# A change to a kernel

A Trainium2 kernel in raw Bass. Each change is traced through the code before it is run; then its result is given, and at the end why.

## The inputs

From the reference program:

~~~python
kernel_name = 'mk_prb_d1_jaxref_r4_a6d52a'
~~~

The reference program's inputs, by name, type and shape:

~~~text
L0_attn_x: float32 [1, 4096, 256]
L0_attn_Wq: float32 [256, 256]
L0_attn_bq: float32 [256]
L0_attn_Wk: float32 [256, 256]
L0_attn_bk: float32 [256]
L0_attn_Wv: float32 [256, 256]
L0_attn_bv: float32 [256]
L0_attn_Wo: float32 [256, 256]
L0_attn_bo: float32 [256]
L0_attn_gamma: float32 [256]
L0_attn_beta: float32 [256]
L0_attn_W1: float32 [256, 1024]
L0_attn_b1: float32 [1024]
L0_attn_W2: float32 [1024, 256]
L0_attn_b2: float32 [256]
L0_ffn_gate_w: float32 [8, 256]
L0_ffn_gate_b: float32 [8]
L0_ffn_up_w: float32 [8, 816, 256]
L0_ffn_up_b: float32 [8, 816]
L0_ffn_gp_w: float32 [8, 816, 256]
L0_ffn_gp_b: float32 [8, 816]
L0_ffn_down_w: float32 [8, 256, 816]
L0_ffn_down_b: float32 [8, 256]
~~~

## The kernel

This version passes the check below. Parts that the changes do not touch are left out, as marked.

~~~python
import concourse.bass as bass
from concourse import mybir
from collections import namedtuple
from contextlib import ExitStack
import numpy as np
F32, F32R = mybir.dt.float32, mybir.dt.float32r
I32, U32 = mybir.dt.int32, mybir.dt.uint32
ALU, ACT, AX = mybir.AluOpType, mybir.ActivationFunctionType, mybir.AxisListType
ds = bass.ds
P = 128
S, D, H, DH, WIN = 4096, 256, 8, 32, 64
KC = D // P
F1 = 4 * D
FC1 = F1 // P
E, F = 8, 816
NT = S // P
GT = 4
FILLS = 6
GN = GT * P
NG = S // GN
# ... lines 21 to 25 left out
BT = 2 * P
NF = 2 * S // BT
NS = (2 * S + E * (P - 1)) // P - 2 * NF
NB = NF + NS
SLOTS = NF * BT + NS * P
REC = D + 2
FCH = 7
FR = F - (FCH - 1) * P
# ... lines 34 to 36 left out
DWW = FCH * D
ROWS_AT = 4
DV = 4
GA = 3
# ... lines 41 to 44 left out
C_ID, C_TRI, C_ONE, C_REV, C_TOK, C_BLK = 0, P, 2 * P, 3 * P, 3 * P + E, 3 * P + E + NT
C_EPS = C_BLK + NB
# ... lines 47 to 73 left out
SEGMENTS = dict(lead=LEAD, first=FIRST, mid=TURN, last=LAST, tail=TAIL)
assert all(len(uses) % 2 == 0 for uses in SEGMENTS.values())
Turn = namedtuple("Turn", "seg g f")
LEADING, OPENING, CLOSING, TRAILING = Turn("lead", 0, 0), Turn("first", 0, 0), Turn("last", NG - 1, NG - 2), Turn("tail", NG, NG - 1)
def uses_before(turn, count):
# ... lines 79 to 83 left out
    if turn.seg == "tail":
        return lead + opening + (NG - 2) * middle + count(LAST)
# ... lines 86 to 94 left out
def turned_rows(turn, n):
    return 1 - n, t_count(1 - n, turn.g * GT + GT, 1 if turn.seg == "last" else 2, turn)
# ... lines 97 to 102 left out
def program(nc, x, wq, wk, wv, wo, w1, w2, gate, rows, cols, gu_rec, dw_rec, bi_rec, const, out):
    xt_dram = nc.dram_tensor("xt_dram", (KC, P, PADROWS), F32, kind="Internal").ap().rearrange("k p s -> p k s")
    xs_dram = nc.dram_tensor("xs_dram", (SLOTS, REC), F32, kind="Internal").ap()
    with ExitStack() as ctx:
        def sems(names):
            return [ctx.enter_context(nc.semaphore(n)) for n in names.split()]
        def phase():
            stack = ExitStack()
            def tile(name, shape, dtype=F32):
                return stack.enter_context(nc.sbuf_tensor(name, [P, *shape] if isinstance(shape, list) else shape, dtype))
# ... lines 113 to 118 left out
        ident, eps = cst[:, C_ID:C_ID + P], cst[:, C_EPS:C_EPS + 1]
        xn = tile("xn", [NT, D])
        blk_e = tile("blk_e", (1, 2 * NB), I32)
# ... lines 122 to 159 left out
        rb, fold = tile("rb", [NB, E]), tile("fold", [NT, E])
        rbs, new = tile("rbs", [NB]), tile("new", [NB])
# ... lines 162 to 176 left out
        third, tile = phase()
        raw_gu = tile("raw_gu", [2, GUW])
        xr = tile("xr", [2, 2, REC])
        raw_dw = tile("raw_dw", [2, DWW])
        bias = tile("bias", [2, BIW])
# ... lines 182 to 188 stand in the diff
        kept, dest = tile("kept", [4], U32), tile("dest", [4], U32)
        kept_w, wgt = tile("kept_w", [2, 2]), tile("wgt", [2, 2])
        third.close()
        const_loaded, small_loaded, zrec_ready, xs_filled, pads_filled = sems("const_loaded small_loaded zrec_ready xs_filled pads_filled")
        late_loaded, sd_warm, xw_zero, first_hi = sems("late_loaded sd_warm xw_zero first_hi")
        wraw_loaded = sems("wraw_loaded_0 wraw_loaded_1 wraw_loaded_2 wraw_loaded_3 wraw_loaded_4")
        wraw_hi, wraw_split = sems("wraw_hi wraw_split")
        xg_loaded = sems(" ".join(f"xg_loaded_{g}" for g in range(NG)))
        xt_stored = sems("xt_stored_0 xt_stored_1 xt_stored_2 xt_stored_3")
        stats6, stats_ready, sd_ready, rstd_ready, shift_ready, xn_ready = sems("stats6 stats_ready sd_ready rstd_ready shift_ready xn_ready")
        xt_full, gate_zero, gate_full, lt_copied, logits_full = sems("xt_full gate_zero gate_full lt_copied logits_full")
        xt_copied = sems("xt_copied_0 xt_copied_1")
        route, route_exp, weights_ready, slots_ready, counts_kept, rank_ready, jump_ready, slot_step = sems("route route_exp weights_ready slots_ready counts_kept rank_ready jump_ready slot_step")
        staged, = sems("staged")
        scattered = sems("scattered_0 scattered_1")
        win_loaded, xw_hi, xw_split, xres_loaded = sems("win_loaded xw_hi xw_split xres_loaded")
        m_full, m_free = sems("m_full_0 m_full_1"), sems("m_free_0 m_free_1")
        m_hi, = sems("m_hi")
        s_full, masked = sems("s_full masked")
        t_full, t_free = sems("t_full_0 t_full_1"), sems("t_free_0 t_free_1")
        k_kept, v_kept = sems("k_kept v_kept")
        nbq_ready, probs_ready, share_kept, share_ready = sems("nbq_ready probs_ready share_kept share_ready")
        bo_ready, xb_ready, ln6, ln_stats, ln_sd, ln_rstd, scaled, x2_ready, x2_half, x2_summed = sems(
            "bo_ready xb_ready ln6 ln_stats ln_sd ln_rstd scaled x2_ready x2_half x2_summed")
# ... lines 213 to 218 stand in the diff
        y_sent = sems("y_sent_0 y_sent_1")
        out_stored, = sems("out_stored")
        x_g = x.rearrange("(g t p) d -> g p t d", t=GT, p=P)
        out_g = out.rearrange("(g t p) d -> g p t d", t=GT, p=P)
        DENSE = [(wq, wq_s, KC, D), (wk, wk_s, KC, D), (wv, wv_s, KC, D), (w1, w1_s, KC, F1), (w2, w2_s, FC1, D)]
        passed = dict(zip((mybir.EngineType.SP, mybir.EngineType.Pool, mybir.EngineType.DVE), sems("passed_sp passed_pool passed_dve")))
# ... lines 225 to 230 left out
        def wait_first_done(eng):
            for stored in xt_stored:
                eng.wait_ge(stored, 16 * (NG // GH))
# ... lines 234 to 249 left out
        def ring(c):
            return c % 3 if c < FCH - 1 else 3
        def before(b, c):
            n = FCH * b + (c - 2 if 3 <= c < FCH - 1 else c - 3 if c < 3 else 0)
            return None if isinstance(b, int) and n <= 0 else n
        def settle(eng):
            eng.sem_inc(passed[eng.engine])
        def through(b, p, n):
            return (b - p) * (n // 2) + n
        def blocks_of(eng, body):
            body(0, 0)
            body(1, 1)
            with eng.Fori(0, (NF - 4) // 2) as i:
                body(i * 2 + 2, 0)
                body(i * 2 + 3, 1)
            for b in range(NF - 2, NB):
                body(b, b % 2)
        def tiles_of(b):
            return 1 if isinstance(b, int) and b >= NF else 2
        def sent_by(b, p):
            return 16 * sum(tiles_of(n) for n in range(p, b, 2))
        def gu_cols(c):
            return slice(c * GUC, (c + 1) * GUC if c < FCH - 1 else GUW)
        def turns_of(eng, turn):
            turn(OPENING)
            with eng.Fori(0, NG - 2) as f:
# ... lines 276 to 279 left out
        def _(sp):
# ... lines 281 to 292 left out
            def fill_pad():
                sp.wait_ge(zrec_ready, 2)
                sp.dma_start(xt_dram[:, :, WIN + S:PADROWS], zrec[:, 0:KC * WIN].rearrange("p (k s) -> p k s", k=KC)).then_inc(pads_filled, 16)
            def store_xt(g):
                wait_copied(sp, g + 1)
                sp.dma_start(xt_dram[:, :, WIN + g * GN:WIN + (g + 1) * GN], xt[:, g % GH]).then_inc(xt_stored[g % GH], 16)
            def fill(n):
                tiles = SLOTS // P
                first, last = n * tiles // FILLS, (n + 1) * tiles // FILLS
                sp.dma_start(xs_dram.rearrange("(n p) c -> p n c", p=P)[:, first:last, :],
                             across(zrec[:, :], [P, last - first, REC])).then_inc(xs_filled, 16)
# ... lines 304 to 314 left out
            for g in range(GH, NG):
# ... lines 316 to 322 left out
            for g in range(GH + 1, NG):
# ... lines 324 to 330 left out
            def load_record(dst, records, b, loaded):
                e = sp.value_load(blk_e[0:1, ds(b, 1)], min_val=0, max_val=E - 1)
                new = sp.value_load(blk_e[0:1, ds(b + NB, 1)], min_val=0, max_val=1)
# ... lines 334 to 339 left out
            def load_rows_of(b, p, wait=True):
# ... lines 341 to 345 left out
                if tiles_of(b) == 2:
                    sp.dma_start(xr[:, p], xs_dram[ds(b * BT, BT), :].rearrange("(t p) c -> p t c", p=P)).then_inc(xr_loaded[p], 16)
                else:
                    sp.dma_start(xr[:, p, 0], xs_dram[ds((b + NF) * P, P), :]).then_inc(xr_loaded[p], 16)
            def load_dw(b, p, wait=True):
                if wait:
                    sp.wait_ge(dw_split, (b - 1) * DV)
                    settle(sp)
                    sp.wait_ge(dw_split_pool, (b - 1) * (FCH - DV))
                settle(sp)
                e = sp.value_load(blk_e[0:1, ds(b, 1)], min_val=0, max_val=E - 1)
                new = sp.value_load(blk_e[0:1, ds(b + NB, 1)], min_val=0, max_val=1)
                whole, tail = slice(0, DWW - D), slice(DWW - D, DWW)
                for at, of, cs in ((slice(0, P), slice(0, P), whole), (slice(0, WIN), slice(0, WIN), tail), (slice(WIN, P), slice(0, WIN), tail)):
                    sp.dma_start(raw_dw[at, p, cs], dw_rec[ds(e, 1), of, cs].rearrange("o p w -> p (o w)"), cond=new).then_inc(dw_loaded[p], 16)
            def load_bias(b, p, wait=True):
# ... lines 362 to 364 left out
                load_record(bias[:, p], bi_rec, b, bi_loaded[p])
# ... lines 366 to 373 left out
            with sp.Fori(0, NG - 3) as f:
# ... lines 375 to 378 left out
            turn(Turn("mid", NG - 2, NG - 3))
            b, n = late_value(Turn("mid", NG - 2, NG - 3), GT)
# ... lines 381 to 386 left out
            sp.wait_ge(m_full[b], n + 1)
            for k in range(2):
                sp.wait_ge(scattered[k], 16 * NT)
            sp.wait_ge(xs_filled, 16 * FILLS)
            for b in range(2):
# ... lines 392 to 400 stand in the diff
            load_gu(2, 0)
            load_rows_of(2, 0)
            load_bias(2, 0)
            def load_block(b, p):
                load_gu(b, p)
                load_dw(b - 1, 1 - p)
                load_rows_of(b, p)
                load_bias(b, p)
            with sp.Fori(0, (NF - 4) // 2) as i:
                load_block(i * 2 + 3, 1)
                load_block(i * 2 + 4, 0)
            for b in range(NF - 1, NB):
                load_block(b, b % 2)
            load_dw(NB - 1, (NB - 1) % 2)
            for p in range(2):
                sp.wait_ge(y_sent[p], sent_by(NB, p))
            sp.wait_ge(out_stored, 16 * NG)
        @block.gpsimd
        def _(pool):
# ... lines 420 to 431 left out
            def split_window(g, cs):
                pool.wait_ge(win_loaded, g * 16)
                settle(pool)
                nc.gpsimd.tensor_copy(xw_h[:, :, cs], xwin[:, :, cs]).then_inc(xw_hi, 1)
                pool.wait_ge(xw_hi, g + 1)
                nc.gpsimd.tensor_tensor(xw_l[:, :, cs], xwin[:, :, cs], xw_h[:, :, cs].bitcast(F32), ALU.subtract).then_inc(xw_split, 1)
            def split_first_window():
                pool.wait_ge(zrec_ready, 2)
                for part in (xw_h, xw_l):
                    nc.gpsimd.tensor_copy(part[:, :, 0:WIN], zrec[:, 0:KC * WIN].rearrange("p (k s) -> p k s", k=KC)).then_inc(xw_zero, 1)
                for g, to, of in ((0, slice(WIN, WIN + GN), slice(0, GN)), (1, slice(WIN + GN, WN), slice(0, WIN))):
# ... lines 443 to 446 left out
                    for k in range(KC):
                        ins = nc.gpsimd.tensor_tensor(xw_l[:, k, to], xt[:, g, k, of], xw_h[:, k, to].bitcast(F32), ALU.subtract)
# ... lines 449 to 451 left out
            def split_dense(n):
# ... lines 453 to 456 left out
                pieces = [slice(at, at + GN) for at in range(0, chunks * width, GN)]
                for cs in pieces:
                    ins = nc.gpsimd.tensor_copy(hi[:, cs], w[:, cs])
                ins.then_inc(wraw_hi, 1)
                pool.wait_ge(wraw_hi, n + 1)
                for cs in pieces:
                    ins = nc.gpsimd.tensor_tensor(lo[:, cs], w[:, cs], hi[:, cs].bitcast(F32), ALU.subtract)
# ... lines 464 to 484 left out
            split_window(1, slice(WIN, WN))
# ... lines 486 to 498 left out
            follow(nc.gpsimd.tensor_tensor(rt[11][:, :, :], src[:, :, :], rt[5][:, :, :], ALU.subtract))
# ... lines 500 to 524 left out
            def residual(g):
                pool.wait_ge(xres_loaded, g * 16 + 16)
                for j in range(GT):
# ... lines 528 to 530 left out
                    nc.gpsimd.tensor_tensor(xres[:, j, :], xres[:, j, :], b2_b, ALU.add).then_inc(x2_summed, 1)
            pool.wait_ge(xs_filled, 16 * FILLS)
            pool.wait_ge(weights_ready, 1)
            with pool.Fori(0, NG - 2) as g:
# ... lines 535 to 540 left out
                split_window(g + 2, slice(WIN, WN))
                settle(pool)
            scatter(NG - 2)
            residual(NG - 2)
            add_bias(NG - 1)
            scatter(NG - 1)
            residual(NG - 1)
            wait_dense_done(pool)
            def keep_meta(b, p):
                pool.wait_ge(xr_loaded[p], through(b, p, 16))
                settle(pool)
                n = tiles_of(b)
                nc.gpsimd.tensor_copy(kept[:, 2 * p:2 * p + n], xr[:, p, 0:n, D].bitcast(U32)).then_inc(y_kept, 1)
                nc.gpsimd.tensor_copy(kept_w[:, p, 0:n], xr[:, p, 0:n, D + 1]).then_inc(y_kept, 1)
            def use_meta(b, p):
                pool.wait_ge(y_kept, b * 2 + 2)
                settle(pool)
                if not isinstance(b, int) or b >= 2:
                    pool.wait_ge(y_sent[p], sent_by(b, p) if isinstance(b, int) else (b - p) * 16)
                    settle(pool)
                n = tiles_of(b)
                nc.gpsimd.tensor_copy(dest[:, 2 * p:2 * p + n], kept[:, 2 * p:2 * p + n]).then_inc(meta_ready, 1)
                nc.gpsimd.tensor_copy(wgt[:, p, 0:n], kept_w[:, p, 0:n]).then_inc(meta_ready, 1)
            def dw_low(b, p, c):
# ... lines 565 to 571 stand in the diff
                    pool.wait_ge(h_split, b * FCH + c)
                    settle(pool)
                pool.wait_ge(hhi_ready, b * FCH + (c + 1))
                n = tiles_of(b) * P
                low = ht[0:m, p, 1, c, 0:n] if c < FCH - 1 else ht[WIN:WIN + m, p, 0, c, 0:n]
                nc.gpsimd.tensor_tensor(low, hf[0:m, ring(c), 0:n], ht[0:m, p, 0, c, 0:n].bitcast(F32), ALU.subtract).then_inc(h_split, 1)
                if c == FCH - 1:
                    pool.wait_ge(h_split, b * FCH + FCH)
            def send(b, p):
                pool.wait_ge(y_ready, b + 1)
                if not isinstance(b, int) or b >= 1:
                    settle(pool)
                    pool.wait_ge(y_sent[1 - p], sent_by(b, 1 - p) if isinstance(b, int) else (b + p) * 16)
                settle(pool)
                for t in range(tiles_of(b)):
                    index = dest[:, 2 * p + t:2 * p + t + 1]
# ... lines 588 to 594 stand in the diff
                        dw_low(b - 1, 1 - p, DV + c)
                    if c == 2:
# ... lines 597 to 605 stand in the diff
                    send(b - 2, p)
            for b in range(3):
                body(b, b % 2)
# ... lines 609 to 619 stand in the diff
                act.wait_ge(stats_ready, g * GT + GT)
                nc.scalar.activation(sd[:, g % 2], mv[:, g % 2, :, 1], ACT.Sqrt, bias=eps).then_inc(sd_ready, 1)
            def normalise_group(g):
                act.wait_ge(shift_ready, g + 1)
                for t in range(GT):
                    nc.scalar.activation(xn[:, g * GT + t, :], rows_in(g)[:, t, :], ACT.Identity, bias=shift[:, g % 2, t:t + 1],
                                         scale=rstd[:, g % 2, t:t + 1]).then_inc(xn_ready, 1)
            def copy_group(g):
# ... lines 628 to 632 left out
                nc.scalar.activation(xt[:, g % GH, 0, :], bank[2 * (g % 2)][:, :], ACT.Copy).then_inc(xt_copied[0], 1)
            def copy_logits(h):
                act.wait_ge(gate_full, h + 1)
                nc.scalar.activation(lt[:, h, :], bank[4 + h][:, :], ACT.Copy).then_inc(lt_copied, 1)
# ... lines 637 to 644 left out
            def v_copy(at, j):
                b, n = m_use(f"V{j}", at)
                bk = full(f"V{j}", at)
                nc.scalar.activation(v[:, j, :, :], bk[:, 0:D].rearrange("p (h d) -> p h d", d=DH), ACT.Copy).then_inc(m_free[b], 1)
            def v_late(at, j):
                b, n = late_value(at, j)
                act.wait_ge(t_full[b], n)
                nc.scalar.activation(v[:, j, :, :], t_bank[b][:, 0:D].rearrange("p (h d) -> p h d", d=DH), ACT.Copy).then_inc(t_free[b], 1)
            def v_front(at):
                b, n = m_use("V1", at)
                act.wait_ge(m_full[b], n + 1)
                nc.scalar.activation(v[:, 0, :, :], v[:, GT, :, :], ACT.Copy).then_inc(v_kept, 1)
# ... lines 657 to 663 left out
            def pt_copy(at, j, r):
                act.wait_ge(t_full[r % 2], t_count(r % 2, at.g * GT + j, r // 2 + 1, at))
                nc.scalar.activation(pt[:, r].rearrange("p a n -> p (a n)"), t_bank[r % 2][:, :], ACT.Copy).then_inc(t_free[r % 2], 1)
            def shares_copy(at, j):
                act.wait_ge(t_full[0], t_count(0, at.g * GT + j, 3, at))
                nc.scalar.activation(shares[:, j % 2, :], t_bank[0][:, 0:D], ACT.Copy).then_inc(t_free[0], 1)
            def x2_hi(at):
                for n in range(2):
                    b, uses = turned_rows(at, n)
                    act.wait_ge(t_full[b], uses)
                    nc.scalar.activation(x2t_h[:, :, n * BT:(n + 1) * BT], t_bank[b][:, :].rearrange("p (k c) -> p k c", k=KC), ACT.Copy).then_inc(m_hi, 1)
            def gelu(at):
                for c in range(FC1):
# ... lines 677 to 682 left out
                    nc.scalar.activation(h_h[:, c, :], h1[:, c % 2, :], ACT.Copy).then_inc(gelu_hi, 1)
# ... lines 684 to 688 left out
            for g in range(NG):
                if 1 <= g < NG - 1:
# ... lines 691 to 696 left out
                if g == GH + 1:
# ... lines 698 to 700 left out
                    nc.scalar.activation(nbq[:, :], col[:, 0:KC], ACT.Copy, scale=-SCALE).then_inc(nbq_ready, 1)
# ... lines 702 to 704 left out
            copy_group(NG - 1)
            act.wait_ge(rstd_ready, NG)
# ... lines 707 to 714 left out
            def turn(at):
                g, more = at.g, at.seg != "last"
                for j in range(GT):
# ... lines 718 to 721 left out
                    elif j < GT - 1:
                        probs(at, j + 1, 0)
                    elif more:
                        v_copy(at, 2)
                    pt_copy(at, j, 2)
                    if more and j == 2:
# ... lines 728 to 731 left out
                    if more and j == 2:
# ... lines 733 to 739 left out
                    if more and j == 2:
                        v_front(at)
                        v_copy(at, 1)
                    elif more and j == GT - 1:
# ... lines 744 to 750 left out
                if more:
# ... lines 752 to 754 left out
                nc.scalar.activation(sd2[:, :], mv2[:, :, 1], ACT.Sqrt, bias=eps).then_inc(ln_sd, 1)
# ... lines 756 to 758 left out
            def rows_hi(b, p):
                act.wait_ge(ct_full, b + 1)
                n = tiles_of(b) * P
                nc.scalar.activation(xt_h[:, p, :, 0:n], bank[4][:, :].rearrange("p (k c) -> p k c", k=KC)[:, :, 0:n], ACT.Copy).then_inc(ct_hi, 1)
            def gate_bias(b, p, c):
                act.wait_ge(gu_full, b * FCH + (c + 1))
                n = tiles_of(b) * P
                if c < FCH - 1:
                    nc.scalar.activation(gs[:, ring(c), 0:n], bank[ring(c)][:, 0:n], ACT.Identity, bias=bias[:, p, c:c + 1]).then_inc(gs_ready, 1)
                else:
                    nc.scalar.activation(gs[WIN:WIN + FR, 3, 0:n], bank[3][0:FR, 0:n], ACT.Identity, bias=bias[0:FR, p, c:c + 1]).then_inc(gs_ready, 1)
            def silu(b, p, c):
                m = P if c < FCH - 1 else FR
                act.wait_ge(z_ready, b * FCH + (c + 1))
                n = tiles_of(b) * P
                nc.scalar.activation(hf[0:m, ring(c), 0:n], hf[0:m, ring(c), 0:n], ACT.Silu).then_inc(hf_ready, 1)
                if c == 0 and (not isinstance(b, int) or b >= 2):
                    act.wait_ge(y_full, b - 1)
                act.wait_ge(hf_ready, b * FCH + (c + 1))
                nc.scalar.activation(ht[0:m, p, 0, c, 0:n], hf[0:m, ring(c), 0:n], ACT.Copy).then_inc(hhi_ready, 1)
            def gu_high(b, p, c):
                if c == FCH - GA:
                    act.wait_ge(gu_loaded[p], through(b, p, 16))
                    if not isinstance(b, int) or b >= 2:
                        act.wait_ge(gu_full, (b - 1) * FCH)
                nc.scalar.activation(gu_s[p][:, 0, gu_cols(c)], raw_gu[:, p, gu_cols(c)], ACT.Copy).then_inc(gu_hi_act, 1)
            def dw_high(b, p):
                act.wait_ge(dw_loaded[p], through(b, p, 48))
# ... lines 787 to 793 stand in the diff
                for c in range(FCH + 1):
                    if c < FCH:
                        gate_bias(b, p, c)
                    if c >= 1:
# ... lines 798 to 813 stand in the diff
        def _(dve):
            nc.vector.memset(sd[:, 1], 1.0).then_inc(sd_warm, 1)
            def statistics(g):
                dve.wait_ge(xg_loaded[g], 16)
                for t in range(GT):
# ... lines 819 to 857 left out
            def route_second():
                link(nc.vector.scalar_tensor_tensor(rt[3][:, :, :], one1[:, :, :], -3e38, logits[:, :, :], ALU.mult, ALU.add))
                pick(rt[3], r1[2], one2, rt[4], r1[3])
                link(nc.vector.tensor_tensor(rt[7][:, :, :], logits[:, :, :], spread(r1[0][:, :], big), ALU.subtract))
                link(nc.vector.tensor_tensor(r1[5][:, :], r1[2][:, :], r1[0][:, :], ALU.subtract))
# ... lines 863 to 884 left out
            def route_starts():
# ... lines 886 to 892 left out
                link(nc.vector.tensor_tensor(pairs[:, E - 1:E], halves[:, E - 1:E], pairs[:, E - 1:E], ALU.subtract))
# ... lines 894 to 901 left out
                link(nc.vector.tensor_scalar(ends[:, :], ends[:, :], float(NF), None, ALU.min))
                full = r8[4]
                link(nc.vector.tensor_tensor(full[:, 1:E], ends[:, 1:E], ends[:, 0:E - 1], ALU.subtract))
# ... lines 905 to 909 left out
                link(nc.vector.tensor_tensor(r8[11][:, :], singles[:, :], single[:, :], ALU.subtract))
                link(nc.vector.tensor_tensor(r8[12][:, :], ends[:, :], full[:, :], ALU.subtract))
                link(nc.vector.tensor_scalar(r8[13][:, :], r8[12][:, :], float(BT), None, ALU.mult))
                link(nc.vector.tensor_scalar(r8[14][:, :], full[:, :], float(BT), None, ALU.mult))
                link(nc.vector.tensor_scalar(r8[16][:, :], r8[11][:, :], float(P), float(NF * BT), ALU.mult, ALU.add))
# ... lines 915 to 918 left out
            def route_blocks():
                for at, end, ends in ((0, NF, r8[3]), (NF, NB, r8[10])):
# ... lines 921 to 924 left out
                link(nc.vector.tensor_copy(new[0:1, :], cst[0:1, C_ONE:C_ONE + NB]))
                link(nc.vector.tensor_tensor(new[0:1, 2:NB], rbs[0:1, 2:NB], rbs[0:1, 0:NB - 2], ALU.not_equal))
                link(nc.vector.tensor_copy(blk_e[0:1, NB:2 * NB], new[0:1, :]))
                nc.vector.tensor_copy(blk_e[0:1, 0:NB], rbs[0:1, :]).then_inc(slots_ready, 1)
# ... lines 929 to 976 left out
            def attention_stats(at, j):
# ... lines 978 to 985 left out
                nc.vector.scalar_tensor_tensor(x2[:, j, :], x2[:, j, :], mv2[:, j, 0:1], gam_b, ALU.subtract, ALU.mult).then_inc(scaled, 1)
# ... lines 987 to 993 left out
            def x2_lo(at, n):
# ... lines 995 to 997 left out
                cs = slice(n * BT, (n + 1) * BT)
                nc.vector.tensor_tensor(x2t_l[:, :, cs], t_bank[b][:, :].rearrange("p (k c) -> p k c", k=KC), x2t_h[:, :, cs].bitcast(F32), ALU.subtract).then_inc(t_free[b], 1)
            def gelu_lo(g, c):
                dve.wait_ge(gelu_hi, g * FC1 + (c + 1))
                nc.vector.tensor_tensor(h_l[:, c, :], h1[:, c % 2, :], h_h[:, c, :].bitcast(F32), ALU.subtract).then_inc(gelu_split, 1)
            def dense_sum(at, j):
# ... lines 1004 to 1006 left out
                dve.wait_ge(x2_summed, at.f * GT + (j + 1))
# ... lines 1008 to 1013 left out
            for g in range(NG):
                if g + 1 < NG:
                    shift_group(g + 1)
                if g + 2 < NG:
# ... lines 1018 to 1020 left out
                if g == NG - 2:
# ... lines 1022 to 1026 left out
            copy_group(NG - 1)
# ... lines 1028 to 1035 left out
            def turn(at):
                g, more = at.g, at.seg != "last"
                for j in range(GT):
                    ahead = more or j < GT - 1
                    mask = end if at.seg == "last" and j == GT - 2 else mid
# ... lines 1041 to 1053 left out
                    if more and j == 2:
# ... lines 1055 to 1061 left out
                    elif j == 1 and at.seg == "first":
                        keep_counts(at)
                    elif j == 0:
                        dense_sum(at, 0)
                        dense_sum(at, 1)
                    elif j == 1 and at.seg != "first":
                        dense_sum(at, 2)
                    normalise(at, j)
                    if more and j == 2:
                        k_copy(at, 1)
                    if at.seg == "first":
                        if j == 1:
                            route_starts()
                        elif j == 2:
                            route_weights()
                        elif j == 3:
                            route_blocks()
                if at.seg != "first":
                    dve.wait_ge(x2_summed, at.f * GT + GT)
# ... lines 1081 to 1092 left out
            gelu_lo(NG - 1, FC1 - 1)
            def gu_high(b, p, c):
                if c == 0:
                    if not isinstance(b, int) or b >= 2:
                        dve.wait_ge(gu_full, (b - 1) * FCH)
                        settle(dve)
                    dve.wait_ge(gu_loaded[p], through(b, p, 16))
                nc.vector.tensor_copy(gu_s[p][:, 0, gu_cols(c)], raw_gu[:, p, gu_cols(c)]).then_inc(gu_hi, 1)
            def gu_low(b, p, c):
                if c < FCH - GA:
                    dve.wait_ge(gu_hi, b * (FCH - GA) + (c + 1))
# ... lines 1104 to 1117 stand in the diff
                    nc.vector.scalar_tensor_tensor(hf[:, ring(c), 0:m], bank[ring(c)][:, BT:BT + m], bias[:, p, FCH + c:FCH + c + 1], gs[:, ring(c), 0:m],
                                                   ALU.add, ALU.mult).then_inc(z_ready, 1)
                else:
                    nc.vector.scalar_tensor_tensor(hf[0:FR, 3, 0:m], bank[3][WIN:WIN + FR, 0:m], bias[WIN:WIN + FR, p, FCH + c:FCH + c + 1], gs[WIN:WIN + FR, 3, 0:m],
                                                   ALU.add, ALU.mult).then_inc(z_ready, 1)
            def rows_lo(b, p):
                dve.wait_ge(ct_hi, b + 1)
                n = tiles_of(b) * P
                nc.vector.tensor_tensor(xt_l[:, p, :, 0:n], bank[4][:, :].rearrange("p (k c) -> p k c", k=KC)[:, :, 0:n], xt_h[:, p, :, 0:n].bitcast(F32),
                                        ALU.subtract).then_inc(ct_split, 1)
            def weigh(b, p):
                dve.wait_ge(y_full, b + 1)
                dve.wait_ge(meta_ready, b * 2 + 2)
                if not isinstance(b, int) or b >= 2:
                    dve.wait_ge(y_sent[p], sent_by(b, p) if isinstance(b, int) else (b - p) * 16)
                for t in range(tiles_of(b)):
                    ins = nc.vector.tensor_scalar(ys[:, p, t, :], bank[5 + p][:, t * D:(t + 1) * D], wgt[:, p, t:t + 1], None, ALU.mult)
                ins.then_inc(y_ready, 1)
            def body(b, p):
                dve.wait_ge(bi_loaded[p], through(b, p, 16))
                more = not isinstance(b, int) or b < NB - 1
                for c in range(FCH):
                    up_times_gate(b, p, c)
                    if more and c < FCH - GA:
                        gu_low(b + 1, 1 - p, c)
                    if c == 2 and (not isinstance(b, int) or b >= 2):
# ... lines 1144 to 1158 stand in the diff
                        gu_high(0, 0, c)
                    gu_low(0, 0, c)
            gu_first(0, 1)
            dense_sum(TRAILING, 0)
            gu_first(2, 3)
            dense_sum(TRAILING, 1)
            rows_lo(0, 0)
            gu_first(4, 5)
            dense_sum(TRAILING, 2)
            gu_first(6)
            dense_sum(TRAILING, 3)
            wait_dense_done(dve)
            for p in range(2):
# ... lines 1172 to 1186 stand in the diff
        def _(pe):
            def passes(dst, lhs, rhs, start, stop):
                nc.tensor.matmul(dst, lhs[0], rhs[0], start=start, stop=False)
                nc.tensor.matmul(dst, lhs[0], rhs[1], start=False, stop=False)
                return nc.tensor.matmul(dst, lhs[1], rhs[0], start=False, stop=stop)
# ... lines 1192 to 1211 left out
            def take(name, at, after=()):
# ... lines 1213 to 1217 left out
                if not isinstance(n, int) or n > 0:
                    pe.wait_ge(m_free[b], n)
                return m_bank[b], m_full[b]
            every = slice(None)
            def parts(w, k, cs):
                return [w[:, part, k, cs] for part in range(2)]
            def pair(h, l, *index):
                return [h[index], l[index]]
            def query(at, c):
                bk, full = take(f"Q{c}", at)
                for k in range(KC):
                    ins = passes(bk[:, :], parts(wq_s, k, slice(c * P, (c + 1) * P)), pair(xw_h, xw_l, every, k, slice(WIN, WIN + GN)), k == 0, k == KC - 1)
                ins.then_inc(full, 1)
            def keys_lead(n):
                c, half = n // 2, n % 2
                bk, full = take(f"K{n}", LEADING)
                for k in range(KC):
                    ins = passes(bk[:, 0:WN // 2], parts(wk_s, k, slice(c * P, (c + 1) * P)),
                                 pair(xw_h, xw_l, every, k, slice(half * WN // 2, (half + 1) * WN // 2)), k == 0, k == KC - 1)
                ins.then_inc(full, 1)
            def keys(at, c):
                bk, full = take(f"K{c}", at)
                for k in range(KC):
                    ins = passes(bk[:, :], parts(wk_s, k, slice(c * P, (c + 1) * P)), pair(xw_h, xw_l, every, k, slice(P, WN)), k == 0, k == KC - 1)
                ins.then_inc(full, 1)
            def values(at, j):
                bk, full = take(f"V{j}", at)
                for k in range(KC):
                    ins = passes(bk[:, 0:D], pair(xw_h, xw_l, every, k, slice(j * P, (j + 1) * P)), parts(wv_s, k, every), k == 0, k == KC - 1)
                ins.then_inc(full, 1)
            def values_late(at, j):
                b, n = late_value(at, j)
                pe.wait_ge(t_free[b], n)
                for k in range(KC):
                    ins = passes(t_bank[b][:, 0:D], pair(xw_h, xw_l, every, k, slice(j * P, (j + 1) * P)), parts(wv_s, k, every), k == 0, k == KC - 1)
                ins.then_inc(t_full[b], 1)
            def scores(at, j):
# ... lines 1255 to 1257 left out
                for c in range(KC):
                    for r in range(PAIRS):
                        rows = slice(r * DH, (r + 1) * DH)
# ... lines 1261 to 1302 left out
            def widen(at):
                bk, full = take("F0", at)
                for n in range(2):
                    b, uses = turned_rows(at, n)
                    pe.wait_ge(t_free[b], uses + 1)
                    cs = slice(n * BT, (n + 1) * BT)
# ... lines 1309 to 1354 left out
            turn_group(NG - 1)
# ... lines 1356 to 1359 left out
            wait_copied(pe, NG)
# ... lines 1361 to 1373 left out
            def turn(at):
                g, more = at.g, at.seg != "last"
# ... lines 1376 to 1404 left out
                if more:
# ... lines 1406 to 1408 left out
                if more:
# ... lines 1410 to 1413 left out
                if more:
# ... lines 1415 to 1420 left out
                if more:
# ... lines 1422 to 1425 left out
                if more:
# ... lines 1427 to 1432 left out
                if more:
# ... lines 1434 to 1439 left out
            def turn_rows(b, p):
                pe.wait_ge(xr_loaded[p], through(b, p, 16))
                pe.wait_ge(ct_split, b)
                for k in range(KC):
                    for t in range(tiles_of(b)):
                        ins = nc.tensor.transpose(bank[4][:, k * BT + t * P:k * BT + (t + 1) * P], xr[:, p, t, k * P:(k + 1) * P], ident)
                ins.then_inc(ct_full, 1)
            def gate_up(b, p):
                pe.wait_ge(ct_split, b + 1)
                rows = tiles_of(b) * P
                for c in range(FCH):
                    pe.wait_ge(gu_split, b * FCH + (c + 1))
                    n = before(b, c)
                    if n is not None:
                        pe.wait_ge(z_ready, n)
                    w = P if c < FCH - 1 else GRW
                    for part in range(2 if c < FCH - 1 else 1):
                        for k in range(KC):
                            o = c * GUC + (k * 2 * P + part * P if c < FCH - 1 else k * GRW)
                            ins = passes(bank[ring(c)][0:w, part * BT:part * BT + rows], [gu_s[p][:, i, o:o + w] for i in range(2)],
                                         [xt_h[:, p, k, 0:rows], xt_l[:, p, k, 0:rows]], k == 0, k == KC - 1)
                    ins.then_inc(gu_full, 1)
                    if c == ROWS_AT - 1 and (not isinstance(b, int) or b < NB - 1):
                        turn_rows(b + 1, 1 - p)
# ... lines 1464 to 1484 stand in the diff
                if not isinstance(b, int) or b >= 1:
                    down(b - 1, 1 - p)
            narrow(TRAILING, 0, range(FC1))
            narrow(TRAILING, 1, range(FC1))
            turn_rows(0, 0)
            narrow(TRAILING, 2, range(FC1))
            narrow(TRAILING, 3, range(FC1))
            blocks_of(pe, body)
            down(NB - 1, (NB - 1) % 2)
def kernel(**inputs):
# ... lines 1495 to 1508 left out
    for c in range(FCH):
        for k in range(KC):
# ... lines 1511 to 1514 left out
            else:
                o = c * GUC + k * GRW
                gu[:, :, o:o + FR] = gate_t[:, k, :, c * P:F]
                gu[:, :, o + WIN:o + WIN + FR] = up_t[:, k, :, c * P:F]
# ... lines 1519 to 1521 left out
    down = down.reshape(E, FCH, P, D).transpose(0, 2, 1, 3).reshape(E, P, DWW)
    bi = np.zeros((E, P, BIW), np.float32)
    for n, (name, last) in enumerate((("gp_b", 0), ("up_b", WIN))):
        v = a["L0_ffn_" + name]
        bi[:, :, n * FCH:n * FCH + FCH - 1] = v[:, 0:(FCH - 1) * P].reshape(E, FCH - 1, P).transpose(0, 2, 1)
        bi[:, last:last + FR, n * FCH + FCH - 1] = v[:, (FCH - 1) * P:F]
# ... lines 1528 to 1539 left out
~~~

## The check

Each version is built for the chip and then run in the instruction-level simulator with its race detector on. The run must end, and the outputs must be finite and agree with the reference within bounds. A version can fail by a data race, a semaphore race, a deadlock, NaN or inf, wrong values, a read of memory that it has not written, or a refusal by the build. The simulator fills memory that was never written with NaN and refuses most reads of bytes that still belong to an earlier tile.

## Change 1, to the kernel above

~~~diff
--- before.py
+++ after.py
@@ -182,7 +182,7 @@
         assert 2 * GUW <= 3 * 2 * KC * D + WT * D + 2 * KC * WN
         gs, hf = (tile(n, [4, BT]) for n in ("gs", "hf"))
         gu_s = [tile(n, [2, GUW], F32R) for n in ("gu_s1", "gu_s0")][::-1]
-        dw_s = tile("dw_s", [2, 2, DWW], F32R)
+        dw_s = [tile(n, [2, DWW], F32R) for n in ("dw_s1", "dw_s0")][::-1]
         xt_h, xt_l = (tile(n, [2, KC, BT], F32R) for n in ("xt_h", "xt_l"))
         ht = tile("ht", [2, 2, FCH, BT], F32R)
         ys = tile("ys", [2, 2, D])
@@ -213,6 +213,7 @@
         gelu_hi, gelu_split = sems("gelu_hi gelu_split")
         gu_loaded, dw_loaded, bi_loaded, xr_loaded = (sems(f"{n}_0 {n}_1") for n in ("gu_loaded", "dw_loaded", "bi_loaded", "xr_loaded"))
         gu_hi, gu_hi_act, gu_split, dw_hi, dw_split, dw_split_pool = sems("gu_hi gu_hi_act gu_split dw_hi dw_split dw_split_pool")
+        silu_warm, last_split = sems("silu_warm last_split")
         ct_full, ct_hi, ct_split = sems("ct_full ct_hi ct_split")
         gu_full, gs_ready, z_ready, hf_ready, hhi_ready, h_split, pad_high = sems("gu_full gs_ready z_ready hf_ready hhi_ready h_split pad_high")
         y_full, y_ready, y_kept, meta_ready = sems("y_full y_ready y_kept meta_ready")
@@ -392,9 +393,9 @@
                 load_rows_of(b, b, False)
             b, n = m_use(f"F{FC1 - 1}", CLOSING)
             sp.wait_ge(m_full[b], n + 1)
+            load_dw(0, 0, False)
             load_bias(0, 0, False)
             load_bias(1, 1, False)
-            load_dw(0, 0, False)
             load_dw(1, 1, False)
             wait_dense_done(sp)
             store_out(NG - 1)
@@ -565,7 +566,7 @@
                 cs = slice(c * D, (c + 1) * D)
                 if c == DV:
                     pool.wait_ge(dw_hi, b * 2 + 2)
-                nc.gpsimd.tensor_tensor(dw_s[:, p, 1, cs], raw_dw[:, p, cs], dw_s[:, p, 0, cs].bitcast(F32), ALU.subtract).then_inc(dw_split_pool, 1)
+                nc.gpsimd.tensor_tensor(dw_s[p][:, 1, cs], raw_dw[:, p, cs], dw_s[p][:, 0, cs].bitcast(F32), ALU.subtract).then_inc(dw_split_pool, 1)
             def h_low(b, p, c):
                 m = P if c < FCH - 1 else FR
                 if c == FCH - 1:
@@ -588,7 +589,6 @@
                     nc.gpsimd.indirect_dma_start(out, bass.IndirectOffsetOnAxis(index, 0), ys[:, p, t, :], None,
                                                  bounds_check=S - 1, oob_is_err=False, compute_op=ALU.add).then_inc(y_sent[p], 16)
             def body(b, p):
-                more = not isinstance(b, int) or b < NB - 1
                 for c in range(FCH):
                     h_low(b, p, c)
                     if c < FCH - DV and (not isinstance(b, int) or b >= 1):
@@ -597,9 +597,6 @@
                         keep_meta(b, p)
                         if not isinstance(b, int) or b >= 1:
                             use_meta(b - 1, 1 - p)
-                    if c == ROWS_AT and not more:
-                        for n in range(DV, FCH):
-                            dw_low(b, p, n)
                 if isinstance(b, int) and b == 2:
                     pool.wait_ge(out_stored, 16 * NG)
                 if not isinstance(b, int) or b >= 2:
@@ -609,11 +606,17 @@
             with pool.Fori(0, (NF - 4) // 2) as i:
                 body(i * 2 + 3, 1)
                 body(i * 2 + 4, 0)
-            for b in range(NF - 1, NB):
+            for b in range(NF - 1, NB - 1):
                 body(b, b % 2)
-            send(NB - 2, (NB - 2) % 2)
-            use_meta(NB - 1, (NB - 1) % 2)
-            send(NB - 1, (NB - 1) % 2)
+            last, side = NB - 1, (NB - 1) % 2
+            for c in range(DV, FCH):
+                dw_low(last - 1, 1 - side, c)
+            keep_meta(last, side)
+            use_meta(last - 1, 1 - side)
+            send(last - 2, side)
+            use_meta(last, side)
+            send(last - 1, 1 - side)
+            send(last, side)
         @block.scalar
         def _(act):
             def sqrt_group(g):
@@ -787,7 +790,7 @@
                 if not isinstance(b, int) or b >= 2:
                     act.wait_ge(y_full, b - 1)
                 for cs in (slice(0, DV * D), slice(DV * D, DWW)):
-                    nc.scalar.activation(dw_s[:, p, 0, cs], raw_dw[:, p, cs], ACT.Copy).then_inc(dw_hi, 1)
+                    nc.scalar.activation(dw_s[p][:, 0, cs], raw_dw[:, p, cs], ACT.Copy).then_inc(dw_hi, 1)
             def body(b, p):
                 act.wait_ge(bi_loaded[p], through(b, p, 16))
                 more = not isinstance(b, int) or b < NB - 1
@@ -798,16 +801,22 @@
                         silu(b, p, c - 1)
                     if c == ROWS_AT and more:
                         rows_hi(b + 1, 1 - p)
-                    elif c == ROWS_AT:
+                    if c == 1 and not more:
                         dw_high(b, p)
-                if more:
+                if more and (not isinstance(b, int) or b >= 1):
                     for c in range(FCH - GA, FCH):
                         gu_high(b + 1, 1 - p, c)
                     dw_high(b, p)
             for c in range(FCH - GA, FCH):
                 gu_high(0, 0, c)
             rows_hi(0, 0)
+            nc.scalar.activation(xt_h[:, 1, 0, 0:1], eps, ACT.Silu).then_inc(silu_warm, 1)
+            act.wait_ge(x2_summed, NG * GT)
+            act.wait_ge(silu_warm, 1)
+            dw_high(0, 0)
             wait_dense_done(act)
+            for c in range(FCH - GA, FCH):
+                gu_high(1, 1, c)
             act.wait_ge(pad_high, 2)
             blocks_of(act, body)
         @block.vector
@@ -1104,14 +1113,28 @@
                 else:
                     dve.wait_ge(gu_hi_act, b * GA + (c + 1 - (FCH - GA)))
                 nc.vector.tensor_tensor(gu_s[p][:, 1, gu_cols(c)], raw_gu[:, p, gu_cols(c)], gu_s[p][:, 0, gu_cols(c)].bitcast(F32), ALU.subtract).then_inc(gu_split, 1)
+            def dw_low_rest(b, p):
+                dve.wait_ge(dw_hi, b * 2 + 2)
+                cs = slice(DV * D, DWW)
+                nc.vector.tensor_tensor(dw_s[p][:, 1, cs], raw_dw[:, p, cs], dw_s[p][:, 0, cs].bitcast(F32), ALU.subtract).then_inc(dw_split, FCH - DV)
+            def h_low(b, p, c):
+                m = P if c < FCH - 1 else FR
+                dve.wait_ge(hhi_ready, b * FCH + (c + 1))
+                if c == FCH - 1:
+                    dve.wait_ge(last_split, c)
+                n = tiles_of(b) * P
+                low = ht[0:m, p, 1, c, 0:n] if c < FCH - 1 else ht[WIN:WIN + m, p, 0, c, 0:n]
+                nc.vector.tensor_tensor(low, hf[0:m, ring(c), 0:n], ht[0:m, p, 0, c, 0:n].bitcast(F32), ALU.subtract).then_inc(last_split, 1)
             def dw_low(b, p):
                 dve.wait_ge(dw_hi, b * 2 + 1)
                 cs = slice(0, DV * D)
-                nc.vector.tensor_tensor(dw_s[:, p, 1, cs], raw_dw[:, p, cs], dw_s[:, p, 0, cs].bitcast(F32), ALU.subtract).then_inc(dw_split, DV)
+                nc.vector.tensor_tensor(dw_s[p][:, 1, cs], raw_dw[:, p, cs], dw_s[p][:, 0, cs].bitcast(F32), ALU.subtract).then_inc(dw_split, DV)
             def up_times_gate(b, p, c):
                 dve.wait_ge(gs_ready, b * FCH + (c + 1))
                 n = before(b, c)
-                if n is not None:
+                if isinstance(b, int) and b == NB - 1 and n > FCH * b:
+                    dve.wait_ge(last_split, n - FCH * b)
+                elif n is not None:
                     dve.wait_ge(h_split, n)
                 m = tiles_of(b) * P
                 if c < FCH - 1:
@@ -1144,15 +1167,46 @@
                         weigh(b - 2, p)
                     if more and c == ROWS_AT:
                         rows_lo(b + 1, 1 - p)
-                    elif c == ROWS_AT:
-                        dw_low(b, p)
                 if not isinstance(b, int) or b < NB - 2:
                     for c in range(FCH - GA):
                         gu_high(b + 2, p, c)
-                if more:
-                    for c in range(FCH - GA, FCH):
-                        gu_low(b + 1, 1 - p, c)
-                    dw_low(b, p)
+                for c in range(FCH - GA, FCH):
+                    gu_low(b + 1, 1 - p, c)
+                dw_low(b, p)
+            def body_first():
+                dve.wait_ge(bi_loaded[0], 16)
+                for c in range(FCH):
+                    up_times_gate(0, 0, c)
+                    gu_low(1, 1, c)
+                    if c == ROWS_AT:
+                        rows_lo(1, 1)
+            def body_second():
+                dve.wait_ge(bi_loaded[1], 16)
+                for c in range(FCH):
+                    up_times_gate(1, 1, c)
+                    if c == 2:
+                        dw_low(0, 0)
+                    if c >= FCH - DV:
+                        gu_high(2, 0, c - (FCH - DV))
+                        gu_low(2, 0, c - (FCH - DV))
+                    if c == ROWS_AT:
+                        rows_lo(2, 0)
+                for c in range(FCH - GA):
+                    gu_high(3, 1, c)
+                for c in range(FCH - GA, FCH):
+                    gu_low(2, 0, c)
+                dw_low(1, 1)
+            def body_last(b, p):
+                dve.wait_ge(bi_loaded[p], through(b, p, 16))
+                weigh(b - 2, p)
+                for c in range(FCH):
+                    up_times_gate(b, p, c)
+                    if c:
+                        h_low(b, p, c - 1)
+                    if c == 2:
+                        dw_low(b, p)
+                        dw_low_rest(b, p)
+                h_low(b, p, FCH - 1)
             def gu_first(*chunks):
                 for c in chunks:
                     if c < FCH - GA:
@@ -1172,15 +1226,16 @@
                 nc.vector.tensor_copy(ht[:, p, 0, FCH - 1, :], cst[:, C_HOT:C_HOT + 1].to_broadcast([P, BT])).then_inc(pad_high, 1)
             for c in range(FCH - GA):
                 gu_high(1, 1, c)
-            body(0, 0)
-            body(1, 1)
+            body_first()
+            body_second()
             body(2, 0)
             body(3, 1)
             with dve.Fori(0, (NF - 6) // 2) as i:
                 body(i * 2 + 4, 0)
                 body(i * 2 + 5, 1)
-            for b in range(NF - 2, NB):
+            for b in range(NF - 2, NB - 1):
                 body(b, b % 2)
+            body_last(NB - 1, (NB - 1) % 2)
             for b in (NB - 2, NB - 1):
                 weigh(b, b % 2)
         @block.tensor
@@ -1464,21 +1519,26 @@
             def down(b, p):
                 if isinstance(b, int) and b == 0:
                     wait_dense_done(pe)
+                last = isinstance(b, int) and b == NB - 1
                 pe.wait_ge(dw_split, b * DV + DV)
-                pe.wait_ge(h_split, b * FCH + FCH)
+                if last:
+                    pe.wait_ge(dw_split, b * DV + FCH)
+                    pe.wait_ge(last_split, FCH)
+                else:
+                    pe.wait_ge(h_split, b * FCH + FCH)
                 if not isinstance(b, int) or b >= 2:
                     pe.wait_ge(y_ready, b - 1)
                 for t in range(tiles_of(b)):
                     for c in range(FCH - 1):
-                        if t == 0 and c >= DV:
+                        if t == 0 and c >= DV and not last:
                             pe.wait_ge(dw_split_pool, b * (FCH - DV) + (c - DV + 1))
                         passes(bank[5 + p][:, t * D:(t + 1) * D], [ht[:, p, i, c, t * P:(t + 1) * P] for i in range(2)],
-                               [dw_s[:, p, i, c * D:(c + 1) * D] for i in range(2)], c == 0, False)
-                    if t == 0:
+                               [dw_s[p][:, i, c * D:(c + 1) * D] for i in range(2)], c == 0, False)
+                    if t == 0 and not last:
                         pe.wait_ge(dw_split_pool, b * (FCH - DV) + (FCH - DV))
                     for i in range(2):
                         ins = nc.tensor.matmul(bank[5 + p][:, t * D:(t + 1) * D], ht[:, p, 0, FCH - 1, t * P:(t + 1) * P],
-                                               dw_s[:, p, i, DWW - D:DWW], start=False, stop=i == 1)
+                                               dw_s[p][:, i, DWW - D:DWW], start=False, stop=i == 1)
                 ins.then_inc(y_full, 1)
             def body(b, p):
                 gate_up(b, p)
~~~

### Trace

1. Hunks in order.
 - `dw_s` becomes two tiles `dw_s1`, `dw_s0`, reversed into a list, each `[2, DWW]`; same total bytes.
 - New semaphores `silu_warm`, `last_split`.
 - SP: `load_dw(0, 0)` goes ahead of the bias loads.
 - Pool: `dw_s[p]`; `body` no longer serves the last block; a new ending of low halves, metadata and sends.
 - ACT: last `dw_high` at c == 1; `body(0)` skips `gu_high(1)` and `dw_high(0)`, which move before the blocks; Silu warm-up writes `xt_h[:, 1, 0, 0:1]`.
 - DVE: new `dw_low_rest`, `h_low`, `body_first`, `body_second`, `body_last`; changed wait in `up_times_gate`.
 - PE: `down` of the last block waits on `dw_split` and `last_split`.

2. Constants: NF = 32, NS = 71 - 64 = 7, NB = 39. The last block is 38 with p = 0 and one tile; FCH = 7, DV = 4, GA = 3.

3. Does any user still index `dw_s` in four dimensions? The printed users (Pool `dw_low`, ACT `dw_high`, DVE `dw_low` and `dw_low_rest`, `down`) all use `dw_s[p][:, i, ...]`, and p is a Python int in `blocks_of` and each written loop. Total size is unchanged (2*2*1792 words), so no space question arises.

4. SP start. `load_dw(0, 0, False)` still follows `sp.wait_ge(m_full[b], n + 1)`; its three DMAs give `dw_loaded[0]` = 48. ACT waits for through(0,0,48) = 48 before `wait_dense_done(act)`. SP issues that load before its own `wait_dense_done(sp)`, so no cycle forms there.

5. ACT early work. `x2_summed` gets one increment per j in Pool's `residual`, 32 over eight groups, and `residual(NG - 1)` stands before `wait_dense_done(pool)`. The wait for NG*GT = 32 is reachable. The warm-up cell is rewritten by `rows_hi(1, 1)` on ACT, and `act.wait_ge(silu_warm, 1)` separates the two. Do `dw_s0` part 0 and `xt_h` slot 1 lie over a dense buffer that is still live? The layout lines 162 to 176 are left out, so this stays undecided. The split into reversed tiles and the `x2_summed` wait concern this placement, but they do not prove it.

6. ACT counts. `gu_high(1,1,4..6)` waits `gu_loaded[1]` >= 16 and brings `gu_hi_act` to 6. `body(0)` skips both; `body(1)` does `gu_high(2,0,·)` (after `gu_full` >= 7) and `dw_high(1,1)`, bringing `dw_hi` to 4. No block is done twice or missed.

7. DVE `body_first`. `gu_low(1,1,c)` for c = 4..6 waits `gu_hi_act` >= 4, 5, 6: present from step 6. `rows_lo(1,1)` waits `ct_hi` >= 2, from ACT at c == 4 after `turn_rows(1,1)`, issued by PE at chunk 3. These do not depend on later DVE work.

8. DVE `body_second`. `dw_low(0,0)` at c = 2 needs `dw_hi` >= 1: done early. PE runs `gate_up(1)` before `down(0)`, so delaying `dw_split` = 4 blocks nothing ahead of it. At c = 3..6, `gu_high(2,0,0..3)` waits `gu_full` >= 7 and `gu_loaded[0]` >= 32, and `gu_low(2,0,k)` waits `gu_hi` >= 9 + k, after 8 earlier increments. Then `gu_high(3,1,·)` waits `gu_full` >= 14. SP must pass `load_gu(2,0)`, rows and bias of block 2 to reach `load_gu(3,1)`; those waits are mostly left out, but block 0 has been consumed and the low halves of block 1 are issued. `load_dw(2,0)` comes after `load_gu(3,1)` and finds `dw_split` >= 4. Finally `gu_low(2,0,4..6)` waits 7..9 on `gu_hi_act`, and `dw_low(1,1)` waits `dw_hi` >= 3, both from the end of ACT `body(1)`.

9. Middle trip, b = 4: `gu_low(5,1,c)` needs `gu_hi` >= 21 + c, and `gu_high(5)` at the end of `body(3)` brings it to 24. Removing `if more` is harmless, since `body` now ends at b = 37, which makes the low halves of block 38.

10. `up_times_gate(38,0,c)`: `before` gives 263, 264, 265, 267, 268, 269, 266. The first three and c = 6 wait `h_split`, which Pool brings to 38*7 = 266 at the end of `body(37)`. c = 3, 4, 5 wait `last_split` >= 1, 2, 3; by then `h_low` 0..1, 0..2, 0..3 have been issued. The `hf` slot reuse is therefore covered.

11. Can `body_last` cycle? `h_low(c-1)` needs ACT `silu(c-1)`, which follows `gate_bias(c)`, which needs `gu_full` for c, which needs `z_ready` of `up(c-3)`. Chunk 1 needs 264, from block 37. ACT's `dw_high(38,0)` at c == 1 waits `y_full` >= 37 (`down(36)`, before `gate_up(38)` on PE) and `dw_loaded[0]` >= 38*24 + 48 = 960. SP's load waits `dw_split` >= 148 and `dw_split_pool` >= 111, the latter reached in Pool `body(37)`. The chain ends.

12. `weigh(36,0)` now comes first. It needs `down(36)`, whose Pool low halves come with `h_low(37,0..2)`, and `meta_ready` >= 74 from `use_meta(36,0)` in Pool `body(37)`. None of these waits on DVE `body_last`.

13. Last down weights. `dw_low` waits 77, `dw_low_rest` waits 78; they add 4 and 3 to 152, giving 159. PE waits 156 and 38*4 + 7 = 159. Overwriting `dw_s[0]` after `down(36)` is ordered through ACT's `y_full` wait and `dw_hi`. The dropped `dw_split_pool` waits concern only columns now made by DVE.

14. New DVE `h_low`: both SBUF inputs start at partition 0, so the Trainium skill's hang condition in "VectorE: DVE Perf Modes" (two SBUF inputs in different quadrants) is not met. The c = 6 output goes to partitions 64..111, guarded by `last_split` >= 6; PE waits 7. Reuse of `ht` slot 0 is ordered by ACT's `y_full` >= 37 before `hhi_ready`.

15. Pool ending. `dw_low(37,1,4..6)` brings `dw_split_pool` to 114, as `down(37)` needs. `keep_meta(38,0)` overwrites `kept` after `use_meta(36,0)`, whose completion the `h_split` >= 266 wait covers. The Trainium skill, "GPSIMD Engine Reference", warns that consecutive Pool instructions are no barrier between cores; these copies keep each partition on its own core.

16. `use_meta(38,0)` now precedes `send(37)`. It waits `y_sent[0]` >= 16*(32 + 3) = 560, which includes `send(36,0)` issued just before; that send waited `y_ready` >= 37, so `weigh(36)` has read `wgt`. `send(37,1)` then uses `dest` of side 1, untouched. `weigh(38)` gets `meta_ready` 78, `send(38)` gets `y_ready` 39, and scatter-adds stay serialised by the `y_sent[1 - p]` waits.

17. Weighing: counts, cycles and reuse close on printed lines. The riskiest access is ACT's early write of `dw_s[0]`, together with the warm-up write to `xt_h` slot 1. `act.wait_ge(x2_summed, NG * GT)` is the line meant to cover the former, while the layout is unseen. No printed line leads to a failure, so a pass is expected, with a data race on overlaid memory as the main alternative.

Verdict before the run: it passes the check (chance of passing: 77 in 100).

### Result

The version passed the check. It also gave the right result on a Trainium2 chip.

## Why change 1 passed

A near version failed with a semaphore race:

~~~text
SemaphoreRace: DVE (I-6267) increments semaphore 208:h_split from 266 to 267 and is not ordered after Pool (I-2844)'s wait for it >= 265, which can be met by Pool (I-2842) (incremented it to 265) and also by this update: on hardware the wait may pass after either.
~~~

From that version to this one:

~~~diff
--- before.py
+++ after.py
@@ -214,5 +214,5 @@
         gu_loaded, dw_loaded, bi_loaded, xr_loaded = (sems(f"{n}_0 {n}_1") for n in ("gu_loaded", "dw_loaded", "bi_loaded", "xr_loaded"))
         gu_hi, gu_hi_act, gu_split, dw_hi, dw_split, dw_split_pool = sems("gu_hi gu_hi_act gu_split dw_hi dw_split dw_split_pool")
-        silu_warm, = sems("silu_warm")
+        silu_warm, last_split = sems("silu_warm last_split")
         ct_full, ct_hi, ct_split = sems("ct_full ct_hi ct_split")
         gu_full, gs_ready, z_ready, hf_ready, hhi_ready, h_split, pad_high = sems("gu_full gs_ready z_ready hf_ready hhi_ready h_split pad_high")
@@ -1117,13 +1117,13 @@
                 dve.wait_ge(dw_hi, b * 2 + 2)
                 cs = slice(DV * D, DWW)
-                nc.vector.tensor_tensor(dw_s[p][:, 1, cs], raw_dw[:, p, cs], dw_s[p][:, 0, cs].bitcast(F32), ALU.subtract).then_inc(dw_split_pool, FCH - DV)
+                nc.vector.tensor_tensor(dw_s[p][:, 1, cs], raw_dw[:, p, cs], dw_s[p][:, 0, cs].bitcast(F32), ALU.subtract).then_inc(dw_split, FCH - DV)
             def h_low(b, p, c):
                 m = P if c < FCH - 1 else FR
                 dve.wait_ge(hhi_ready, b * FCH + (c + 1))
                 if c == FCH - 1:
-                    dve.wait_ge(h_split, b * FCH + c)
+                    dve.wait_ge(last_split, c)
                 n = tiles_of(b) * P
                 low = ht[0:m, p, 1, c, 0:n] if c < FCH - 1 else ht[WIN:WIN + m, p, 0, c, 0:n]
-                nc.vector.tensor_tensor(low, hf[0:m, ring(c), 0:n], ht[0:m, p, 0, c, 0:n].bitcast(F32), ALU.subtract).then_inc(h_split, 1)
+                nc.vector.tensor_tensor(low, hf[0:m, ring(c), 0:n], ht[0:m, p, 0, c, 0:n].bitcast(F32), ALU.subtract).then_inc(last_split, 1)
             def dw_low(b, p):
                 dve.wait_ge(dw_hi, b * 2 + 1)
@@ -1133,5 +1133,7 @@
                 dve.wait_ge(gs_ready, b * FCH + (c + 1))
                 n = before(b, c)
-                if n is not None:
+                if isinstance(b, int) and b == NB - 1 and n > FCH * b:
+                    dve.wait_ge(last_split, n - FCH * b)
+                elif n is not None:
                     dve.wait_ge(h_split, n)
                 m = tiles_of(b) * P
@@ -1518,15 +1520,20 @@
                 if isinstance(b, int) and b == 0:
                     wait_dense_done(pe)
+                last = isinstance(b, int) and b == NB - 1
                 pe.wait_ge(dw_split, b * DV + DV)
-                pe.wait_ge(h_split, b * FCH + FCH)
+                if last:
+                    pe.wait_ge(dw_split, b * DV + FCH)
+                    pe.wait_ge(last_split, FCH)
+                else:
+                    pe.wait_ge(h_split, b * FCH + FCH)
                 if not isinstance(b, int) or b >= 2:
                     pe.wait_ge(y_ready, b - 1)
                 for t in range(tiles_of(b)):
                     for c in range(FCH - 1):
-                        if t == 0 and c >= DV:
+                        if t == 0 and c >= DV and not last:
                             pe.wait_ge(dw_split_pool, b * (FCH - DV) + (c - DV + 1))
                         passes(bank[5 + p][:, t * D:(t + 1) * D], [ht[:, p, i, c, t * P:(t + 1) * P] for i in range(2)],
                                [dw_s[p][:, i, c * D:(c + 1) * D] for i in range(2)], c == 0, False)
-                    if t == 0:
+                    if t == 0 and not last:
                         pe.wait_ge(dw_split_pool, b * (FCH - DV) + (FCH - DV))
                     for i in range(2):
~~~

The hand-over of the last block's low halves from Pool to DVE could most easily have broken. In the passing version DVE's `h_low` ends in `.then_inc(last_split, 1)`, and the printed increments of `h_split` are Pool's alone.

The near version incremented `h_split` there. Pool's `h_low(37,1,6)` waits for 37*7 + 6 = 265, which is the wait the message names. Before its first extra increment, DVE had waited only for 263 and 264, in `up_times_gate(38,0,0)` and `(38,0,1)`. Nothing therefore ordered that increment after Pool's wait, or after the increment to 265 that the wait counted. The run counted it from 266 to 267, but the message says it could also have met the wait.

The rule behind the message: an increment that can meet a wait must be ordered after it, or after the increments that the wait counted, if another increment was meant.

The readers moved too: `up_times_gate` waits `last_split` >= 1, 2, 3 for chunks 3, 4, 5, and the last `down` waits `last_split` >= 7. The same diff moves `dw_low_rest` from `dw_split_pool`, which Pool increments, to DVE's own `dw_split` (152 + 4 + 3 = 159). The message does not name that semaphore, so no run shows a fault on it.

The trace in hindsight. The forecast was right. Steps 10, 13 and 14 recount the new waits correctly, but none asks whether a second engine's increment could meet Pool's wait for 265. That is the reason for `last_split`, and step 17 puts the greatest risk in overlaid memory instead.

Step 11 is partly false: "needs `z_ready` of up(c-3)" fails at c = 6, where `before(38, 6)` is 266, the end of block 37. `up(3)` would give 270. The absence of a cycle still stands.

Steps 5 and 8 rested on left-out layout and load waits. The run reported no race or deadlock there, and the chip gave the right result.

To carry over. When part of one engine's work moves to another engine for the last block, check whether the new increments on a shared semaphore can meet a wait of the old engine while ordered neither after that wait nor after the increments it counts; a separate semaphore, with every reader moved to it, removes that case.
